# A change to a kernel

A Trainium2 kernel in Tile for eight cores. Each change is traced through the code before it is run; then its result is given, and at the end why.

## The inputs

From the reference program:

~~~python
kernel_name = 'mk_xattn_ffn_d1_seqx_r2_866993'
~~~

The reference program's inputs, by name, type and shape, before any split over the cores:

~~~text
x: bfloat16 [8, 512, 512]
ctx_1024: bfloat16 [8, 77, 512]
L0_xattn_Wq: bfloat16 [512, 512]
L0_xattn_bq: bfloat16 [512]
L0_xattn_Wk: bfloat16 [512, 512]
L0_xattn_bk: bfloat16 [512]
L0_xattn_Wv: bfloat16 [512, 512]
L0_xattn_bv: bfloat16 [512]
L0_ffn_W_qkv: bfloat16 [512, 1536]
L0_ffn_b_qkv: bfloat16 [1536]
L0_ffn_W_gate: bfloat16 [512, 8]
L0_ffn_b_gate: bfloat16 [8]
L0_ffn_W_experts: bfloat16 [8, 512, 512]
L0_ffn_b_experts: bfloat16 [8, 512]
~~~

## The kernel

This version passes the check below. Lines that stand in the diff are not repeated here, as marked.

~~~python
import concourse.bass as bass
from concourse import mybir
from concourse.libnrt import (
    PhysicalAddress,
    get_dma_mask_from_physical,
    logical_to_physical_core_id,
)
from concourse.masks import make_identity
BF = mybir.dt.bfloat16
F32 = mybir.dt.float32
ACT = mybir.ActivationFunctionType
OP = mybir.AluOpType
AX = mybir.AxisListType
ENG = mybir.EngineType
GROUP = [list(range(8))]
CORES = ("core_a", "core_b", "hbm")
D, S, E, H, NE = 512, 512, 77, 16, 8
# ... lines 18 to 23 stand in the diff
    x_d = ins["x"][0]
    ext_d = ins["ctx_1024"][0]
    def wt(ap):
        return ap.rearrange("(t p) f -> p t f", p=128)
    with (
        tc.sbuf_pool(name="const", bufs=1) as cst,
        tc.sbuf_pool(name="wts", bufs=1) as wp,
        tc.sbuf_pool(name="act", bufs=1) as ap_,
        tc.sbuf_pool(name="work", bufs=2) as wk,
        tc.sbuf_pool(name="es", bufs=3) as esp,
    ):
        x = ap_.tile([128, 4, D], BF, name="x")
        xr = wt(x_d)
        for t in range(4):
            (nc.sync if t % 2 == 0 else nc.scalar).dma_start(out=x[:, t, :], in_=xr[:, t, :])
        wq = wp.tile([128, 4, D], BF, name="wq")
        wkk = wp.tile([128, 4, D], BF, name="wkk")
        ext = wp.tile([E, D], BF, name="ext")
        wv = wp.tile([128, 4, D], BF, name="wv")
        wqkv = wp.tile([128, 4, 3 * D], BF, name="wqkv")
        wg = wp.tile([128, 4, NE], BF, name="wg")
        we = wp.tile([128, NE, 4, D], BF, name="we")
        rows = wp.tile([12, 128], BF, name="rows")
        bvb = cst.tile([128, D], BF, name="bvb")
        bv2b = cst.tile([128, D], BF, name="bv2b")
        bgb = cst.tile([128, NE], BF, name="bgb")
        bex = cst.tile([NE, D], BF, name="bex")
        nc.scalar.dma_start(out=wkk[:], in_=wt(ins["L0_xattn_Wk"][:, :]))
        nc.sync.dma_start(out=wq[:], in_=wt(ins["L0_xattn_Wq"][:, :]))
        nc.sync.dma_start(out=ext[:], in_=ext_d)
        nc.sync.dma_start(out=rows[0:4, :], in_=ins["L0_xattn_bq"][:].rearrange("(a b) -> a b", b=128))
        nc.sync.dma_start(out=rows[4:12, :], in_=ins["L0_ffn_b_qkv"][0 : 2 * D].rearrange("(a b) -> a b", b=128))
        nc.sync.dma_start(out=bvb[:], in_=ins["L0_xattn_bv"][:].partition_broadcast(128))
        nc.sync.dma_start(out=wv[:], in_=wt(ins["L0_xattn_Wv"][:, :]))
        nc.sync.dma_start(out=wg[:], in_=wt(ins["L0_ffn_W_gate"][:, :]))
        nc.sync.dma_start(out=bgb[:], in_=ins["L0_ffn_b_gate"][:].partition_broadcast(128))
        wqkv_d = wt(ins["L0_ffn_W_qkv"][:, :])
        for j in (2, 0, 1):
            nc.sync.dma_start(out=wqkv[:, :, j * D : (j + 1) * D], in_=wqkv_d[:, :, j * D : (j + 1) * D])
        nc.sync.dma_start(out=bv2b[:], in_=ins["L0_ffn_b_qkv"][2 * D : 3 * D].partition_broadcast(128))
# ... lines 64 to 270 stand in the diff
                        nc.tensor.matmul(
                            sc[:, j, :], k2T[32 * j : 32 * j + 32, g, kt * 128 : (kt + 1) * 128],
                            q2T[32 * j : 32 * j + 32, g, :], start=True, stop=True,
# ... lines 274 to 326 stand in the diff
~~~

## The check

Each version is built for the chip and then run in the instruction-level simulator with its race detector on. The run must end, and the outputs must be finite and agree with the reference within bounds. A version can fail by a data race, a semaphore race, a deadlock, NaN or inf, wrong values, a read of memory that it has not written, or a refusal by the build. The simulator fills memory that was never written with NaN and refuses most reads of bytes that still belong to an earlier tile. Tile gives a tile its slot at its first write; tiles of one tag take their slots in the order in which the code first writes them, while other ready work may be reordered; a deadlock over slots is found when the kernel is built. The race detector takes semaphore waits and drains, with what follows from them, as order. Queue order serves between TensorE's matmuls and transposes, except in the row-tile case below; on another engine it does not order a compute instruction's write after an earlier compute instruction's read, whatever the distance. It also counts as data races, when nothing orders them, two engines on one PSUM bank and 32-partition quadrant, reads included; two matmuls from different row tiles of one tiling mode into one bank and quadrant; and two Pool instructions in which different Q7 cores both read or both write the same 16 partitions, the cores being counted from each operand's start partition. A wait on an engine's compute instruction covers its earlier compute instructions. Most reads of SBUF or PSUM bytes last written under another tensor's name are refused, padding included.

## Change 1, to the kernel above

~~~diff
--- before.py
+++ after.py
@@ -18,6 +18,34 @@
 EPS = 1e-5
 def input_shard_spec():
     return {"x": (CORES, None, None), "ctx_1024": (CORES, None, None)}
+BOUND = 60.0
+def fallback(tc, nc, psum, wk, att, q2T, k2T, vaug, blk, ident, scale):
+    qm = wk.tile([128, 128], BF, name="fqm", bufs=1)
+    mx = wk.tile([128, 1], F32, name="fmx", bufs=1)
+    pr = wk.tile([128, S], BF, name="fpr", bufs=1)
+    pT = wk.tile([128, 4, 128], BF, name="fpT", bufs=1)
+    ri = wk.tile([128, 1], F32, name="fri", bufs=1)
+    with tc.For_i(0, 4, 1) as qt, tc.For_i(0, 4, 1) as g:
+        for j in range(4):
+            sc = psum.tile([128, S], F32, name="fsc", tag="sc")
+            tp = psum.tile([128, 4, 128], BF, name="ftp", tag="po0")
+            po = psum.tile([128, 33], F32, name="fpo", tag="po1")
+            nc.vector.tensor_scalar(qm[:], q2T[:, bass.ds(g, 1), bass.ds(qt * 128, 128)].squeeze(1), blk[:, j : j + 1], None, OP.mult)
+            nc.tensor.matmul(sc[:], qm[:], k2T[:, bass.ds(g, 1), :].squeeze(1), start=True, stop=True)
+            nc.vector.tensor_reduce(mx[:], sc[:], axis=AX.X, op=OP.max)
+            nc.vector.tensor_scalar(mx[:], mx[:], -scale, None, OP.mult)
+            nc.scalar.activation(pr[:], sc[:], ACT.Exp, bias=mx[:], scale=scale)
+            for kt in range(4):
+                nc.tensor.transpose(tp[:, kt, :], pr[:, kt * 128 : (kt + 1) * 128], ident[:])
+            nc.vector.tensor_copy(pT[:], tp[:])
+            for kt in range(4):
+                nc.tensor.matmul(
+                    po[:], pT[:, kt, :], vaug[:, kt, bass.ds(g * 4 + j, 1), :].squeeze(1), start=(kt == 0), stop=(kt == 3)
+                )
+            nc.vector.reciprocal(ri[:], po[:, 32:33])
+            nc.vector.tensor_scalar(
+                att[:, bass.ds(qt, 1), bass.ds(g * 128 + j * 32, 32)].squeeze(1), po[:, 0:32], ri[:], None, OP.mult
+            )
 def kernel(tc, ins, outs):
     nc = tc.nc
     out = outs[0]
@@ -64,207 +92,374 @@
         nc.sync.dma_start(out=bex[:], in_=ins["L0_ffn_b_experts"][:, :])
         for e in range(NE):
             nc.sync.dma_start(out=we[:, e], in_=wt(ins["L0_ffn_W_experts"][e]))
+        zt = cst.tile([128, S], BF, name="zt")
+        nc.vector.memset(zt[:], 0.0)
+        epst = cst.tile([128, 1], F32, name="epst")
+        nc.vector.memset(epst[:], EPS)
         ident = cst.tile([128, 128], BF, name="ident")
         make_identity(nc, ident[:])
-        epst = cst.tile([128, 1], F32, name="epst")
-        nc.vector.memset(epst[:], EPS)
         iota8 = cst.tile([128, NE], F32, name="iota8")
         nc.gpsimd.iota(iota8[:], pattern=[[1, NE]], base=0, channel_multiplier=0, allow_small_or_imprecise_dtypes=True)
+        blk = cst.tile([128, 4], F32, name="blk")
+        nc.gpsimd.memset(blk[:], 1.0)
+        nc.gpsimd.affine_select(
+            out=blk[:], in_=blk[:], pattern=[[-32, 4]], base=0, channel_multiplier=1, compare_op=OP.is_ge, fill=0.0
+        )
+        nc.gpsimd.affine_select(
+            out=blk[:], in_=blk[:], pattern=[[32, 4]], base=31, channel_multiplier=-1, compare_op=OP.is_ge, fill=0.0
+        )
+        ones = cst.tile([128, 1], F32, name="ones")
+        nc.gpsimd.memset(ones[:], 1.0)
         vaug = ap_.tile([128, 4, H, 33], BF, name="vaug")
         nc.gpsimd.memset(vaug[:], 1.0)
-        def layernorm(src, dst, nm, psp):
-            st = wk.tile([128, 4, 6], F32, name=nm + "st")
-            mv = wk.tile([128, 4, 2], F32, name=nm + "mv")
-            rs = wk.tile([128, 4], F32, name=nm + "rs")
-            dT = ap_.tile([128, 4, S], BF, name=nm + "T")
-            for t in range(4):
-                nc.vector.bn_stats(st[:, t, :], src[:, t, :])
-                nc.vector.bn_aggr(mv[:, t, :], st[:, t, :])
-                nc.scalar.activation(rs[:, t : t + 1], mv[:, t, 1:2], ACT.Ln, bias=epst[:])
-                nc.scalar.activation(rs[:, t : t + 1], rs[:, t : t + 1], ACT.Exp, scale=-0.5)
-                nc.vector.tensor_scalar(
-                    dst[:, t, :], src[:, t, :], mv[:, t, 0:1], rs[:, t : t + 1], OP.subtract, OP.mult
-                )
-                tp = psp.tile([128, 4, 128], BF, name="tp", tag="tp", bufs=2)
-                for c in range(4):
-                    nc.tensor.transpose(tp[:, c, :], dst[:, t, c * 128 : (c + 1) * 128], ident[:])
-                if t % 2 == 0:
-                    nc.scalar.copy(dT[:, :, t * 128 : (t + 1) * 128], tp[:])
-                else:
-                    nc.vector.tensor_copy(dT[:, :, t * 128 : (t + 1) * 128], tp[:])
-            return dT
+        dmy = cst.tile([128, 1], F32, name="dmy")
         xb = ap_.tile([128, 4, D], BF, name="xb", tag="xb")
         x1 = ap_.tile([128, 4, D], BF, name="x1")
-        h = ap_.tile([128, 4, D], BF, name="h")
+        h = ap_.tile([128, 4, D], BF, name="h", tag="h")
+        hT = ap_.tile([128, 4, S], BF, name="hT")
         h2 = ap_.tile([128, 4, D], BF, name="h2")
-        with tc.psum_pool(name="psA", bufs=1) as psA:
-            bT = cst.tile([128, 12], F32, name="bT")
-            tpb = psA.tile([128, 12], BF, name="tpb", tag="tp", bufs=2)
-            nc.tensor.transpose(tpb[:], rows[:], ident[:12, :12])
-            nc.vector.tensor_copy(bT[:], tpb[:])
-            wkT = wp.tile([128, 4, D], BF, name="wkT")
-            extT = wp.tile([128, 4, E], BF, name="extT")
-            for hh in range(4):
-                tp = psA.tile([128, 4, 128], BF, name="tp", tag="tp", bufs=2)
+        h2T = ap_.tile([128, 4, S], BF, name="h2T")
+        x1b = ap_.tile([128, 4, D], BF, name="x1b", tag="xb")
+        att = ap_.tile([128, 4, D], BF, name="att", tag="vtok")
+        q2T = ap_.tile([128, 4, S], BF, name="q2T", tag="qT")
+        k2T = ap_.tile([128, 4, S], BF, name="k2T", tag="h")
+        hs = ap_.tile([128, NE, 4, S], BF, name="hs")
+        cb = ap_.tile([128, NE, S], BF, name="cb")
+        cT = wk.tile([NE, 4, 128], BF, name="cT", bufs=1)
+        flag = wk.tile([1, 1], mybir.dt.int32, name="flag", bufs=1)
+        with tc.manual_schedule(engines={ENG.PE, ENG.Activation, ENG.DVE}):
+            with tc.psum_pool(name="psA", bufs=1) as psA:
+                def tpt():
+                    return psA.tile([128, 4, 128], BF, name="tp", tag="tp", bufs=2)
+                def mmt():
+                    return psA.tile([128, S], F32, name="mm", tag="mm", bufs=4)
+                nc.scalar.activation(dmy[:], epst[:], ACT.Sqrt)
+                wu = mmt()
+                for i in range(9):
+                    nc.tensor.matmul(wu[:], zt[:, :128], zt[:], start=True, stop=True)
+                st = wk.tile([128, 4, 6], F32, name="st", bufs=1)
+                mv = wk.tile([128, 4, 2], F32, name="mv", bufs=1)
+                sd = wk.tile([128, 4], F32, name="sd", bufs=1)
+                rs = wk.tile([128, 4], F32, name="rs", bufs=1)
+                wkT = wp.tile([128, 4, D], BF, name="wkT")
+                extT = wp.tile([128, 4, E], BF, name="extT")
+                bT = cst.tile([128, 12], F32, name="bT")
+                def stats(t):
+                    nc.vector.bn_stats(st[:, t, :], x[:, t, :])
+                    nc.vector.bn_aggr(mv[:, t, :], st[:, t, :])
+                    nc.scalar.activation(sd[:, t : t + 1], mv[:, t, 1:2], ACT.Sqrt, bias=epst[:])
+                def norm(t):
+                    nc.vector.reciprocal(rs[:, t : t + 1], sd[:, t : t + 1])
+                    nc.vector.tensor_scalar(
+                        h[:, t, :], x[:, t, :], mv[:, t, 0:1], rs[:, t : t + 1], OP.subtract, OP.mult
+                    )
+                def transp(src, dstT, t):
+                    tp = tpt()
+                    for c in range(4):
+                        nc.tensor.transpose(tp[:, c, :], src[:, t, c * 128 : (c + 1) * 128], ident[:])
+                    nc.scalar.copy(dstT[:, :, t * 128 : (t + 1) * 128], tp[:])
+                def wk_tr(hh):
+                    tp = tpt()
+                    for a in range(4):
+                        nc.tensor.transpose(tp[:, a, :], wkk[:, a, hh * 128 : (hh + 1) * 128], ident[:])
+                    nc.scalar.copy(wkT[:, hh, :], tp[:].rearrange("p a b -> p (a b)"))
+                stats(0)
+                stats(1)
+                norm(0)
+                transp(h, hT, 0)
+                stats(2)
+                norm(1)
+                transp(h, hT, 1)
+                stats(3)
+                nc.scalar.activation(dmy[:], sd[:, 3:4], ACT.Exp, scale=0.0)
+                norm(2)
+                transp(h, hT, 2)
+                norm(3)
+                transp(h, hT, 3)
+                tpb = psA.tile([128, 12], BF, name="tpb", tag="tp", bufs=2)
+                nc.tensor.transpose(tpb[:], rows[:], ident[:12, :12])
+                nc.vector.tensor_copy(bT[:], tpb[:])
+                wk_tr(0)
+                kx = wk.tile([128, 4, E], BF, name="kx", bufs=1)
+                qT = ap_.tile([128, 4, S], BF, name="qT", tag="qT")
+                for c in range(4):
+                    pq = mmt()
+                    for a in range(4):
+                        nc.tensor.matmul(
+                            pq[:], wq[:, a, c * 128 : (c + 1) * 128], hT[:, a, :], start=(a == 0), stop=(a == 3)
+                        )
+                    nc.vector.tensor_scalar(qT[:, c, :], pq[:], bT[:, c : c + 1], None, OP.add)
+                    if c < 3:
+                        wk_tr(c + 1)
+                    if c == 1:
+                        tp = tpt()
+                        for a in range(4):
+                            nc.tensor.transpose(tp[:, a, :E], ext[:, a * 128 : (a + 1) * 128], ident[:E, :E])
+                        nc.scalar.copy(extT[:], tp[:, :, :E])
+                    if c == 2:
+                        pk = psA.tile([128, 4, E], F32, name="pk", tag="mm", bufs=4)
+                        for hh in range(4):
+                            for a in range(4):
+                                nc.tensor.matmul(
+                                    pk[:, hh, :], wkk[:, a, hh * 128 : (hh + 1) * 128], extT[:, a, :],
+                                    start=(a == 0), stop=(a == 3),
+                                )
+                        nc.scalar.copy(kx[:], pk[:])
+                vext = wk.tile([E, D], BF, name="vext", bufs=1)
+                vtok = ap_.tile([128, 4, D], BF, name="vtok", tag="vtok")
+                pe_ = mmt()
                 for a in range(4):
-                    nc.tensor.transpose(tp[:, a, :], wkk[:, a, hh * 128 : (hh + 1) * 128], ident[:])
-                nc.scalar.copy(wkT[:, hh, :], tp[:].rearrange("p a b -> p (a b)"))
-            tp = psA.tile([128, 4, 128], BF, name="tp", tag="tp", bufs=2)
-            for a in range(4):
-                nc.tensor.transpose(tp[:, a, :E], ext[:, a * 128 : (a + 1) * 128], ident[:E, :E])
-            nc.scalar.copy(extT[:], tp[:, :, :E])
-            hT = layernorm(x, h, "h", psA)
-            for t in range(4):
-                nc.gpsimd.tensor_tensor(xb[:, t, :], x[:, t, :], bvb[:], OP.add)
-            kx = wk.tile([128, 4, E], BF, name="kx", bufs=1)
-            pk = psA.tile([128, 4, E], F32, name="pk", tag="mm", bufs=4)
-            for hh in range(4):
-                for a in range(4):
-                    nc.tensor.matmul(
-                        pk[:, hh, :], wkk[:, a, hh * 128 : (hh + 1) * 128], extT[:, a, :], start=(a == 0), stop=(a == 3)
-                    )
-            nc.vector.tensor_copy(kx[:], pk[:])
-            qT = ap_.tile([128, 4, S], BF, name="qT", tag="qT")
-            for c in range(4):
-                pq = psA.tile([128, S], F32, name="pq", tag="mm", bufs=4)
-                for a in range(4):
-                    nc.tensor.matmul(
-                        pq[:], wq[:, a, c * 128 : (c + 1) * 128], hT[:, a, :], start=(a == 0), stop=(a == 3)
-                    )
-                if c % 2 == 0:
-                    nc.scalar.activation(qT[:, c, :], pq[:], ACT.Identity, bias=bT[:, c : c + 1])
-                else:
-                    nc.vector.tensor_scalar(qT[:, c, :], pq[:], bT[:, c : c + 1], None, OP.add)
-            ps_s = psA.tile([128, 4, E], F32, name="ps_s", tag="ss", bufs=1)
-            sself = wk.tile([128, 4], F32, name="sself", bufs=1)
-            for t in range(4):
-                pp = psA.tile([128, D], F32, name="pp", tag="mm", bufs=4)
-                for hh in range(4):
-                    lw = qT[:, hh, t * 128 : (t + 1) * 128]
-                    nc.tensor.matmul(pp[:], lw, wkT[:, hh, :], start=(hh == 0), stop=(hh == 3))
-                    nc.tensor.matmul(ps_s[:, t, :], lw, kx[:, hh, :], start=(hh == 0), stop=(hh == 3))
-                jk = wk.tile([128, D], BF, name="jk")
-                nc.vector.tensor_tensor_reduce(
-                    out=jk[:], in0=pp[:], in1=h[:, t, :], op0=OP.mult, op1=OP.add, scale=1.0, scalar=0.0,
-                    accum_out=sself[:, t : t + 1],
-                )
-            nm = wk.tile([128, 4], F32, name="nm", bufs=1)
-            nc.vector.tensor_reduce(nm[:], ps_s[:], axis=AX.X, op=OP.max)
-            nc.vector.tensor_tensor(nm[:], nm[:], sself[:], OP.max)
-            e0 = wk.tile([128, 4], F32, name="e0", bufs=1)
-            nc.vector.tensor_tensor(e0[:], sself[:], nm[:], OP.subtract)
-            nc.vector.tensor_scalar(nm[:], nm[:], -1.0, None, OP.mult)
-            nc.scalar.activation(e0[:], e0[:], ACT.Exp)
-            ee = wk.tile([128, 4, E], BF, name="ee", bufs=1)
-            ssum = wk.tile([128, 4], F32, name="ssum", bufs=1)
-            for t in range(4):
-                nc.scalar.activation(
-                    ee[:, t, :], ps_s[:, t, :], ACT.Exp, bias=nm[:, t : t + 1], accum_out=ssum[:, t : t + 1]
-                )
-            rr = wk.tile([128, 4], F32, name="rr", bufs=1)
-            nc.vector.tensor_tensor(ssum[:], ssum[:], e0[:], OP.add)
-            nc.vector.reciprocal(rr[:], ssum[:])
-            eT = wk.tile([E, 4, 128], BF, name="eT", bufs=1)
-            tp = psA.tile([128, 4, 128], BF, name="tp", tag="tp", bufs=2)
-            for t in range(4):
-                nc.tensor.transpose(tp[:E, t, :], ee[:, t, :], ident[:])
-            nc.scalar.copy(eT[:], tp[:E])
-            dg = wk.tile([128, 4, 128], BF, name="dg", bufs=1)
-            for t in range(4):
-                nc.vector.tensor_scalar(dg[:, t, :], ident[:], e0[:, t : t + 1], None, OP.mult)
-            zT = ap_.tile([128, 4, S], BF, name="zT", tag="zT")
-            for c in range(4):
-                pz = psA.tile([128, S], F32, name="pz", tag="mm", bufs=4)
-                nc.tensor.matmul(
-                    pz[:], ext[:, c * 128 : (c + 1) * 128], eT[:].rearrange("e t s -> e (t s)"),
-                    start=True, stop=False, skip_group_check=True,
-                )
-                for t in range(4):
-                    nc.tensor.matmul(
-                        pz[:, t * 128 : (t + 1) * 128], h[:, t, c * 128 : (c + 1) * 128], dg[:, t, :],
-                        start=False, stop=(t == 3), skip_group_check=True,
-                    )
-                if c % 2 == 0:
-                    nc.scalar.copy(zT[:, c, :], pz[:])
-                else:
-                    nc.vector.tensor_copy(zT[:, c, :], pz[:])
-            for t in range(4):
-                px = psA.tile([128, D], F32, name="px", tag="mm", bufs=4)
-                for c in range(4):
-                    nc.tensor.matmul(
-                        px[:], zT[:, c, t * 128 : (t + 1) * 128], wv[:, c, :], start=(c == 0), stop=(c == 3)
-                    )
-                nc.vector.scalar_tensor_tensor(x1[:, t, :], px[:], rr[:, t : t + 1], xb[:, t, :], OP.mult, OP.add)
-            h2T = layernorm(x1, h2, "g", psA)
-            x1b = ap_.tile([128, 4, D], BF, name="x1b", tag="xb")
-            for t in range(4):
-                nc.gpsimd.tensor_tensor(x1b[:, t, :], x1[:, t, :], bv2b[:], OP.add)
-            pg = psA.tile([128, 4, NE], F32, name="pg", tag="ss", bufs=1)
-            for t in range(4):
-                pv = psA.tile([128, D], F32, name="pv", tag="mm", bufs=4)
-                for a in range(4):
-                    lw = h2T[:, a, t * 128 : (t + 1) * 128]
-                    nc.tensor.matmul(pv[:], lw, wqkv[:, a, 2 * D :], start=(a == 0), stop=(a == 3))
-                    nc.tensor.matmul(pg[:, t, :], lw, wg[:, a, :], start=(a == 0), stop=(a == 3))
-                nc.scalar.copy(vaug[:, t, :, 0:32], pv[:].rearrange("p (h d) -> p h d", d=32))
-            lg = wk.tile([128, 4, NE], F32, name="lg", bufs=1)
-            nc.vector.tensor_tensor(lg[:], pg[:], bgb[:].unsqueeze(1).to_broadcast([128, 4, NE]), OP.add)
+                    nc.tensor.matmul(pe_[:E, :], extT[:, a, :], wv[:, a, :], start=(a == 0), stop=(a == 3))
+                nc.scalar.copy(vext[:], pe_[:E, :])
+                ps_s = psA.tile([128, 4, E], F32, name="ps_s", tag="ss", bufs=1)
+                sself = wk.tile([128, 4], F32, name="sself", bufs=1)
+                mx = wk.tile([128, 4], F32, name="mx", bufs=1)
+                for t in range(4):
+                    pp = mmt()
+                    for hh in range(4):
+                        lw = qT[:, hh, t * 128 : (t + 1) * 128]
+                        nc.tensor.matmul(ps_s[:, t, :], lw, kx[:, hh, :], start=(hh == 0), stop=(hh == 3))
+                        nc.tensor.matmul(pp[:], lw, wkT[:, hh, :], start=(hh == 0), stop=(hh == 3))
+                    jk = wk.tile([128, D], BF, name="jk")
+                    nc.vector.tensor_reduce(mx[:, t : t + 1], ps_s[:, t, :], axis=AX.X, op=OP.max)
+                    nc.vector.tensor_tensor_reduce(
+                        out=jk[:], in0=pp[:], in1=h[:, t, :], op0=OP.mult, op1=OP.add, scale=1.0, scalar=0.0,
+                        accum_out=sself[:, t : t + 1],
+                    )
+                def v_tok(t):
+                    pv = mmt()
+                    for a in range(4):
+                        nc.tensor.matmul(
+                            pv[:], hT[:, a, t * 128 : (t + 1) * 128], wv[:, a, :], start=(a == 0), stop=(a == 3)
+                        )
+                    return pv
+                nm = wk.tile([128, 4], F32, name="nm", bufs=1)
+                e0 = wk.tile([128, 4], F32, name="e0", bufs=1)
+                ee = wk.tile([128, 4, E], BF, name="ee", bufs=1)
+                ssum = wk.tile([128, 4], F32, name="ssum", bufs=1)
+                rr = wk.tile([128, 4], F32, name="rr", bufs=1)
+                dg = wk.tile([128, 4, 128], BF, name="dg", bufs=1)
+                eT = wk.tile([E, 4, 128], BF, name="eT", bufs=1)
+                nc.vector.tensor_tensor(mx[:], mx[:], sself[:], OP.max)
+                nc.vector.tensor_scalar(nm[:], mx[:], -1.0, None, OP.mult)
+                nc.vector.tensor_tensor(e0[:], sself[:], mx[:], OP.subtract)
+                pv = v_tok(0)
+                nc.scalar.copy(vtok[:, 0, :], pv[:])
+                pv1 = v_tok(1)
+                for t in range(4):
+                    nc.scalar.activation(
+                        ee[:, t, :], ps_s[:, t, :], ACT.Exp, bias=nm[:, t : t + 1], accum_out=ssum[:, t : t + 1]
+                    )
+                nc.scalar.activation(e0[:], e0[:], ACT.Exp)
+                nc.scalar.activation(dmy[:], e0[:, 3:4], ACT.Sqrt)
+                nc.scalar.copy(vtok[:, 1, :], pv1[:])
+                pv2 = v_tok(2)
+                tp = tpt()
+                for t in range(4):
+                    nc.tensor.transpose(tp[:E, t, :], ee[:, t, :], ident[:])
+                for t in range(4):
+                    nc.vector.tensor_scalar(dg[:, t, :], ident[:], e0[:, t : t + 1], None, OP.mult)
+                nc.vector.tensor_copy(eT[:], tp[:E])
+                nc.scalar.copy(vtok[:, 2, :], pv2[:])
+                pv3 = v_tok(3)
+                nc.scalar.copy(vtok[:, 3, :], pv3[:])
+                nc.vector.tensor_tensor(ssum[:], ssum[:], e0[:], OP.add)
+                nc.vector.reciprocal(rr[:], ssum[:])
+                xs = wk.tile([128, 4], F32, name="xs", bufs=1)
+                sq = wk.tile([128, 4], F32, name="sq", bufs=1)
+                pg = psA.tile([128, 4, NE], F32, name="pg", tag="ss", bufs=1)
+                for t in range(4):
+                    nc.gpsimd.tensor_tensor(xb[:, t, :], x[:, t, :], bvb[:], OP.add)
+                def x1_mm(t):
+                    px = mmt()
+                    nc.tensor.matmul(px[:], dg[:, t, :], vtok[:, t, :], start=True, stop=False)
+                    nc.tensor.matmul(px[:], eT[:, t, :], vext[:], start=False, stop=True)
+                    return px
+                def x1_stat(t, px):
+                    nc.vector.scalar_tensor_tensor(
+                        x1[:, t, :], px[:], rr[:, t : t + 1], xb[:, t, :], OP.mult, OP.add,
+                        accum_out=xs[:, t : t + 1],
+                    )
+                    nc.vector.tensor_scalar(xs[:, t : t + 1], xs[:, t : t + 1], -1.0 / D, None, OP.mult)
+                    jk = wk.tile([128, D], BF, name="jk")
+                    nc.scalar.activation(
+                        jk[:], x1[:, t, :], ACT.Square, bias=xs[:, t : t + 1], accum_out=sq[:, t : t + 1]
+                    )
+                    nc.scalar.activation(sq[:, t : t + 1], sq[:, t : t + 1], ACT.Sqrt, bias=epst[:], scale=1.0 / D)
+                def x1_norm(t):
+                    nc.vector.reciprocal(rs[:, t : t + 1], sq[:, t : t + 1])
+                    nc.vector.tensor_scalar(
+                        h2[:, t, :], x1[:, t, :], xs[:, t : t + 1], rs[:, t : t + 1], OP.add, OP.mult
+                    )
+                def v_mm(t):
+                    pv = mmt()
+                    for a in range(4):
+                        lw = h2T[:, a, t * 128 : (t + 1) * 128]
+                        nc.tensor.matmul(pg[:, t, :], lw, wg[:, a, :], start=(a == 0), stop=(a == 3))
+                        nc.tensor.matmul(pv[:], lw, wqkv[:, a, 2 * D :], start=(a == 0), stop=(a == 3))
+                    return pv
+                def v_ev(t, pv, eng):
+                    src = pv[:].rearrange("p (h d) -> p h d", d=32)
+                    if eng is nc.scalar:
+                        eng.copy(vaug[:, t, :, 0:32], src)
+                    else:
+                        eng.tensor_copy(vaug[:, t, :, 0:32], src)
+                px = [x1_mm(t) for t in range(3)]
+                x1_stat(0, px[0])
+                px.append(x1_mm(3))
+                x1_stat(1, px[1])
+                x1_norm(0)
+                transp(h2, h2T, 0)
+                x1_stat(2, px[2])
+                x1_norm(1)
+                transp(h2, h2T, 1)
+                pv0 = v_mm(0)
+                x1_stat(3, px[3])
+                nc.scalar.activation(dmy[:], sq[:, 3:4], ACT.Exp, scale=0.0)
+                x1_norm(2)
+                transp(h2, h2T, 2)
+                pv1 = v_mm(1)
+                x1_norm(3)
+                transp(h2, h2T, 3)
+                v_ev(0, pv0, nc.vector)
+                pv2 = v_mm(2)
+                v_ev(1, pv1, nc.scalar)
+                for t in range(4):
+                    nc.gpsimd.tensor_tensor(x1b[:, t, :], x1[:, t, :], bv2b[:], OP.add)
+                def qk_mm(pool, c, j):
+                    pq = pool.tile([128, S], F32, name="pq2", tag="mm" if pool is psA else "pm", bufs=4 if pool is psA else 2)
+                    return pq, [
+                        (
+                            lambda a=a: nc.tensor.matmul(
+                                pq[:], wqkv[:, a, j * D + c * 128 : j * D + (c + 1) * 128], h2T[:, a, :],
+                                start=(a == 0), stop=(a == 3),
+                            )
+                        )
+                        for a in range(4)
+                    ]
+                mq = wk.tile([128, 2, 4], F32, name="mq", bufs=1)
+                def qk_ev(pq, c, j):
+                    dst = (q2T, k2T)[j]
+                    nc.vector.tensor_scalar(dst[:, c, :], pq[:], bT[:, 4 + 4 * j + c : 5 + 4 * j + c], None, OP.add)
+                def qk_abs(c, j):
+                    nc.vector.tensor_reduce(
+                        mq[:, j, c : c + 1], (q2T, k2T)[j][:, c, :], axis=AX.X, op=OP.max, apply_absolute_value=True
+                    )
+                for j in (1, 0):
+                    pq, fs = qk_mm(psA, 0, j)
+                    for f in fs:
+                        f()
+                    qk_ev(pq, 0, j)
+                pv3 = v_mm(3)
+                v_ev(2, pv2, nc.scalar)
+                v_ev(3, pv3, nc.vector)
+                lg = wk.tile([128, 4, NE], F32, name="lg", bufs=1)
+                nc.vector.tensor_tensor(lg[:], pg[:], bgb[:].unsqueeze(1).to_broadcast([128, 4, NE]), OP.add)
             m8 = wk.tile([128, 4, NE], F32, name="m8", bufs=1)
             i8 = wk.tile([128, 4, NE], mybir.dt.uint32, name="i8", bufs=1)
+            i8f = wk.tile([128, 4, 2], F32, name="i8f", bufs=1)
+            ge = wk.tile([128, 4, NE], F32, name="ge", bufs=1)
+            gs = wk.tile([128, 4], F32, name="gs", bufs=1)
+            k0 = wk.tile([128, 4, NE], F32, name="k0", bufs=1)
+            k1 = wk.tile([128, 4, NE], F32, name="k1", bufs=1)
+            comb = wk.tile([128, 4, NE], BF, name="comb", bufs=1)
             for t in range(4):
                 nc.vector.max(m8[:, t, :], lg[:, t, :])
+            nc.vector.tensor_tensor(ge[:], lg[:], m8[:, :, 0:1].to_broadcast([128, 4, NE]), OP.subtract)
+            for t in range(4):
                 nc.vector.max_index(i8[:, t, :], m8[:, t, :], lg[:, t, :])
-            i8f = wk.tile([128, 4, 2], F32, name="i8f", bufs=1)
             nc.vector.tensor_copy(i8f[:], i8[:, :, 0:2])
-            ge = wk.tile([128, 4, NE], F32, name="ge", bufs=1)
-            gs = wk.tile([128, 4], F32, name="gs", bufs=1)
-            nc.vector.tensor_tensor(ge[:], lg[:], m8[:, :, 0:1].to_broadcast([128, 4, NE]), OP.subtract)
-            nc.scalar.activation(ge[:], ge[:], ACT.Exp)
-            nc.vector.tensor_reduce(gs[:], ge[:], axis=AX.X, op=OP.add)
-            nc.vector.reciprocal(gs[:], gs[:])
-            k0 = wk.tile([128, 4, NE], F32, name="k0", bufs=1)
-            k1 = wk.tile([128, 4, NE], F32, name="k1", bufs=1)
             iob = iota8[:].unsqueeze(1).to_broadcast([128, 4, NE])
             nc.vector.tensor_tensor(k0[:], iob, i8f[:, :, 0:1].to_broadcast([128, 4, NE]), OP.is_equal)
             nc.vector.tensor_tensor(k1[:], iob, i8f[:, :, 1:2].to_broadcast([128, 4, NE]), OP.is_equal)
             nc.vector.tensor_tensor(k0[:], k0[:], k1[:], OP.add)
-            nc.vector.tensor_tensor(k0[:], k0[:], ge[:], OP.mult)
-            comb = wk.tile([128, 4, NE], BF, name="comb", bufs=1)
-            nc.vector.tensor_tensor(comb[:], k0[:], gs[:].unsqueeze(2).to_broadcast([128, 4, NE]), OP.mult)
-            cT = wk.tile([NE, 4, 128], BF, name="cT", bufs=1)
-            tp = psA.tile([128, 4, 128], BF, name="tp", tag="tp", bufs=2)
-            for t in range(4):
-                nc.tensor.transpose(tp[:NE, t, :], comb[:, t, :], ident[:])
-            nc.vector.tensor_copy(cT[:], tp[:NE])
-            cdram = nc.dram_tensor("cdram", [NE, S], BF)
-            nc.sync.dma_start(out=cdram[:, :], in_=cT[:].rearrange("e t s -> e (t s)"))
-            cb = ap_.tile([128, NE, S], BF, name="cb")
-            nc.sync.dma_start(
-                out=cb[:], in_=cdram[:, :].rearrange("e s -> (e s)").partition_broadcast(128).rearrange("p (e s) -> p e s", e=NE)
-            )
-            q2T = ap_.tile([128, 4, S], BF, name="q2T", tag="qT")
-            k2T = ap_.tile([128, 4, S], BF, name="k2T", tag="zT")
-            for c in range(4):
-                for j, dst in ((1, k2T), (0, q2T)):
-                    pq = psA.tile([128, S], F32, name="pq2", tag="mm", bufs=4)
-                    for a in range(4):
+            def gate_exp():
+                nc.scalar.activation(ge[:], ge[:], ACT.Exp)
+            def gate_rest(pool):
+                nc.vector.tensor_reduce(gs[:], ge[:], axis=AX.X, op=OP.add)
+                nc.vector.reciprocal(gs[:], gs[:])
+                nc.vector.tensor_tensor(k0[:], k0[:], ge[:], OP.mult)
+                nc.vector.tensor_tensor(comb[:], k0[:], gs[:].unsqueeze(2).to_broadcast([128, 4, NE]), OP.mult)
+                tp = pool.tile([128, 4, 128], BF, name="ctp", tag="pm", bufs=2)
+                for t in range(4):
+                    nc.tensor.transpose(tp[:NE, t, :], comb[:, t, :], ident[:])
+                nc.vector.tensor_copy(cT[:], tp[:NE])
+                cdram = nc.dram_tensor("cdram", [NE, S], BF)
+                nc.sync.dma_start(out=cdram[:, :], in_=cT[:].rearrange("e t s -> e (t s)"))
+                nc.sync.dma_start(
+                    out=cb[:],
+                    in_=cdram[:, :].rearrange("e s -> (e s)").partition_broadcast(128).rearrange("p (e s) -> p e s", e=NE),
+                )
+            def hs_ev(e):
+                nc.vector.tensor_tensor(hs[:, e], h2T[:], cb[:, e, :].unsqueeze(1).to_broadcast([128, 4, S]), OP.mult)
+            recv = [ap_.tile([128, 8, D], BF, name=f"recv{t}") for t in range(4)]
+            stage = [ap_.tile([128, D], BF, name=f"stage{t}") for t in range(4)]
+            scale = 1.0 / (32.0**0.5)
+            with tc.psum_pool(name="psB", bufs=1, reuse_waits="tile") as psB:
+                state = {"pm": {}}
+                def moe_pm(t):
+                    if t not in state["pm"]:
+                        state["pm"][t] = psB.tile([128, D], F32, name="pm", tag="pm", bufs=2)
+                    return state["pm"][t]
+                def moe_ops(t, lo=0, hi=D):
+                    def bias():
+                        nc.tensor.matmul(moe_pm(t)[:, lo:hi], cT[:, t, :], bex[:, lo:hi], start=True, stop=False)
+                    def mm(e, a):
                         nc.tensor.matmul(
-                            pq[:], wqkv[:, a, j * D + c * 128 : j * D + (c + 1) * 128], h2T[:, a, :],
-                            start=(a == 0), stop=(a == 3),
-                        )
-                    nc.vector.tensor_scalar(dst[:, c, :], pq[:], bT[:, 4 + 4 * j + c : 5 + 4 * j + c], None, OP.add)
-        hs = ap_.tile([128, NE, 4, S], BF, name="hs")
-        for e in range(NE):
-            nc.vector.tensor_tensor(
-                hs[:, e], h2T[:], cb[:, e, :].unsqueeze(1).to_broadcast([128, 4, S]), OP.mult
-            )
-        att = ap_.tile([128, 4, D], BF, name="att")
-        recv = [ap_.tile([128, 8, D], BF, name=f"recv{t}") for t in range(4)]
-        stage = [ap_.tile([128, D], BF, name=f"stage{t}") for t in range(4)]
-        with tc.psum_pool(name="psB", bufs=1, reuse_waits="tile") as psB:
-            for g in range(4):
-                po = [psB.tile([128, 2, 4, 33], F32, name=f"po{i}", tag=f"po{i}") for i in range(2)]
-                for kt in range(4):
+                            moe_pm(t)[:, lo:hi], hs[:, e, a, t * 128 : (t + 1) * 128], we[:, e, a, lo:hi],
+                            start=False, stop=(e == NE - 1 and a == 3),
+                        )
+                    return [bias] + [(lambda e=e, a=a: mm(e, a)) for e in range(NE) for a in range(4)]
+                fill = []
+                for c in range(1, 4):
+                    for j in (1, 0):
+                        def start(c=c, j=j):
+                            state["pq"], state["fs"] = qk_mm(psB, c, j)
+                            state["fs"][0]()
+                        def last(c=c, j=j):
+                            state["fs"][3]()
+                            qk_ev(state["pq"], c, j)
+                        fill += [start, lambda: state["fs"][1](), lambda: state["fs"][2](), last]
+                fill += moe_ops(0) + moe_ops(1)
+                done = [0]
+                def filler(n):
+                    for f in fill[done[0] : done[0] + n]:
+                        f()
+                    done[0] = min(len(fill), done[0] + n)
+                def guard():
+                    mp = wk.tile([128, 4], F32, name="mp", bufs=1)
+                    mp4 = wk.tile([128, 4, 4], F32, name="mp4", bufs=1)
+                    nc.vector.tensor_tensor(mp[:], mq[:, 0, :], mq[:, 1, :], OP.mult)
+                    nc.vector.tensor_tensor(
+                        mp4[:], mp[:].unsqueeze(2).to_broadcast([128, 4, 4]),
+                        blk[:].unsqueeze(1).to_broadcast([128, 4, 4]), OP.mult,
+                    )
+                    pb = psB.tile([1, 16], F32, name="pb", tag="sc")
+                    nc.tensor.matmul(pb[:], ones[:], mp4[:].rearrange("p a b -> p (a b)"), start=True, stop=True)
+                    fl = wk.tile([1, 1], F32, name="fl", bufs=1)
+                    nc.vector.tensor_reduce(fl[:], pb[:], axis=AX.X, op=OP.max)
+                    nc.vector.tensor_scalar(flag[:], fl[:], BOUND / scale, None, OP.is_le)
+                po = None
+                units = [(g, kt) for g in range(4) for kt in range(4)]
+                pend = None
+                FILL = [4] * 4 + [5] * 12
+                def av(g, kt, es, po, j0, j1):
+                    for j in range(j0, j1):
+                        for qt in range(4):
+                            nc.tensor.matmul(
+                                po[qt // 2][:, qt % 2, j, :], es[:, j, qt * 128 : (qt + 1) * 128],
+                                vaug[:, kt, 4 * g + j, :],
+                                start=(kt == 0 and j == 0 and qt % 2 == 0), stop=(kt == 3), skip_group_check=True,
+                            )
+                def po_ev(g, po):
+                    for i in range(2):
+                        ri = wk.tile([128, 2, 4], F32, name="ri")
+                        nc.vector.reciprocal(ri[:], po[i][:, :, :, 32])
+                        nc.vector.tensor_tensor(
+                            att[:, 2 * i : 2 * i + 2, g * 128 : (g + 1) * 128].rearrange("p u (j d) -> p u j d", d=32),
+                            po[i][:, :, :, 0:32], ri[:].unsqueeze(3).to_broadcast([128, 2, 4, 32]), OP.mult,
+                        )
+                for r, (g, kt) in enumerate(units):
                     sc = psB.tile([128, 4, S], F32, name="sc", tag="sc")
                     es = esp.tile([128, 4, S], BF, name="es")
                     for j in range(4):
@@ -274,53 +469,70 @@
                         )
                     for u in range(2):
                         nc.scalar.activation(
-                            es[:, 2 * u : 2 * u + 2, :], sc[:, 2 * u : 2 * u + 2, :], ACT.Exp, scale=1.0 / (32.0**0.5)
-                        )
-                    for j in range(4):
-                        for qt in range(4):
-                            nc.tensor.matmul(
-                                po[qt // 2][:, qt % 2, j, :], es[:, j, qt * 128 : (qt + 1) * 128], vaug[:, kt, 4 * g + j, :],
-                                start=(kt == 0 and j == 0 and qt % 2 == 0), stop=(kt == 3), skip_group_check=True,
-                            )
-                for i in range(2):
-                    ri = wk.tile([128, 2, 4], F32, name="ri")
-                    nc.vector.reciprocal(ri[:], po[i][:, :, :, 32])
-                    for u in range(2):
-                        nc.vector.tensor_tensor(
-                            att[:, 2 * i + u, g * 128 : (g + 1) * 128].rearrange("p (j d) -> p j d", d=32),
-                            po[i][:, u, :, 0:32], ri[:, u, :].unsqueeze(2).to_broadcast([128, 4, 32]), OP.mult,
-                        )
-            with tc.collective(replica_groups=GROUP, shared_outs=[r[:] for r in recv], sems=4) as cc:
-                for t in range(4):
-                    y1 = wk.tile([128, D], BF, name="y1")
-                    nc.gpsimd.tensor_tensor(y1[:], att[:, t, :], x1b[:, t, :], OP.add)
-                    pm = psB.tile([128, D], F32, name="pm", tag="pm", bufs=2)
-                    nc.tensor.matmul(pm[:], cT[:, t, :], bex[:], start=True, stop=False)
-                    for e in range(NE):
-                        for a in range(4):
-                            nc.tensor.matmul(
-                                pm[:], hs[:, e, a, t * 128 : (t + 1) * 128], we[:, e, a, :],
-                                start=False, stop=(e == NE - 1 and a == 3),
-                            )
-                    nc.vector.tensor_tensor(stage[t][:], pm[:], y1[:], OP.add)
-                    rows_t = out[:, t * 128 : (t + 1) * 128, :].rearrange("r p d -> p r d")
-                    for arm in tc.SwitchCoreId([ENG.Pool, ENG.SP], n=256):
-                        me = arm.logical % 8
-                        dst = logical_to_physical_core_id(arm.logical - me, arm.node_id_4, trn_type="TRN2")
-                        if me:
-                            pa = PhysicalAddress.from_phys(dst, node_id=arm.node_id_4)
-                            cc.remote_dma(
-                                recv[t][:, me, :], stage[t][:], remote_sem=cc.sems[t], pid=pa.pnc, routing_id=pa.rid,
-                                dma_engine_mask=get_dma_mask_from_physical(arm.pa.phys, dst),
-                            )
+                            es[:, 2 * u : 2 * u + 2, :], sc[:, 2 * u : 2 * u + 2, :], ACT.Exp, scale=scale
+                        )
+                    if r == 0:
+                        gate_exp()
+                    if pend:
+                        av(*pend, 2, 4)
+                        if pend[1] == 3:
+                            po_ev(pend[0], pend[3])
+                    if kt == 0:
+                        po = [psB.tile([128, 2, 4, 33], F32, name=f"po{i}", tag=f"po{i}") for i in range(2)]
+                    filler(FILL[r])
+                    if r == 0:
+                        gate_rest(psB)
+                    if 4 <= r < 12:
+                        hs_ev(r - 4)
+                        qk_abs((r - 4) // 2, r % 2)
+                    av(g, kt, es, po, 0, 2)
+                    pend = (g, kt, es, po)
+                av(*pend, 2, 4)
+                po_ev(pend[0], pend[3])
+                guard()
+                with tc.collective(replica_groups=GROUP, shared_outs=[r[:] for r in recv], sems=5) as cc:
+                    def send(i, t, lo, hi):
+                        nc.vector.tensor_tensor(stage[t][:, lo:hi], moe_pm(t)[:, lo:hi], x1b[:, t, lo:hi], OP.add)
+                        rows_t = out[:, t * 128 : (t + 1) * 128, lo:hi].rearrange("r p d -> p r d")
+                        for arm in tc.SwitchCoreId([ENG.Pool, ENG.SP], n=256):
+                            me = arm.logical % 8
+                            dst = logical_to_physical_core_id(arm.logical - me, arm.node_id_4, trn_type="TRN2")
+                            if me:
+                                pa = PhysicalAddress.from_phys(dst, node_id=arm.node_id_4)
+                                cc.remote_dma(
+                                    recv[t][:, me, lo:hi], stage[t][:, lo:hi], remote_sem=cc.sems[i], pid=pa.pnc,
+                                    routing_id=pa.rid, dma_engine_mask=get_dma_mask_from_physical(arm.pa.phys, dst),
+                                )
+                            else:
+                                cc.wait_entry_barrier(synchronizes=[recv[t][:, :, lo:hi]])
+                                n = sum(
+                                    get_dma_mask_from_physical(
+                                        logical_to_physical_core_id(arm.logical + r, arm.node_id_4, trn_type="TRN2"), dst
+                                    ).bit_count()
+                                    for r in range(1, 8)
+                                )
+                                nc.sync.dma_start(out=rows_t[:, 0, :], in_=stage[t][:, lo:hi])
+                                cc.wait_inc(cc.sems[i], n, acquire=[recv[t][:, :, lo:hi]])
+                                nc.sync.dma_start(out=rows_t[:, 1:, :], in_=recv[t][:, 1:, lo:hi])
+                    safe = nc.values_load(
+                        flag[:], min_val=0, max_val=1,
+                        skip_runtime_bounds_check_because="the flag is the result of a comparison",
+                    )
+                    with tc.If(safe < 1):
+                        fallback(tc, nc, psB, wk, att, q2T, k2T, vaug, blk, ident, scale)
+                    for t in range(4):
+                        nc.gpsimd.tensor_tensor(x1b[:, t, :], att[:, t, :], x1b[:, t, :], OP.add)
+                    filler(len(fill))
+                    for t in range(4):
+                        if t < 2:
+                            send(t, t, 0, D)
+                        elif t == 2:
+                            for f in moe_ops(2):
+                                f()
+                            send(2, 2, 0, D)
                         else:
-                            cc.wait_entry_barrier(synchronizes=[recv[t][:]])
-                            n = sum(
-                                get_dma_mask_from_physical(
-                                    logical_to_physical_core_id(arm.logical + r, arm.node_id_4, trn_type="TRN2"), dst
-                                ).bit_count()
-                                for r in range(1, 8)
-                            )
-                            nc.sync.dma_start(out=rows_t[:, 0, :], in_=stage[t][:])
-                            cc.wait_inc(cc.sems[t], n, acquire=[recv[t][:]])
-                            nc.sync.dma_start(out=rows_t[:, 1:, :], in_=recv[t][:, 1:, :])
+                            for k, (lo, hi) in enumerate(((0, D // 2), (D // 2, D))):
+                                state["pm"].pop(3, None)
+                                for f in moe_ops(3, lo, hi):
+                                    f()
+                                send(3 + k, 3, lo, hi)
~~~

### Trace

1. Hunks in order.
 - Hunk 1 adds `fallback`: PSUM tags `sc`, `po0`, `po1`, work tiles `fqm`..`fri`, two `For_i` loops.
 - Hunk 2 adds `zt`, `blk`, `ones`, `dmy`. It drops the `layernorm` helper, `zT` and `gT`, newly shares tags (`h`/`k2T`, `vtok`/`att`; `qT`/`q2T` and `xb`/`x1b` were shared before), and puts PE, ACT and DVE under `manual_schedule`.
 - The rest of hunk 2 rewrites phase A (`tp`, `mm`, `ss`) and moves `gate_exp`, `gate_rest`, `hs` and, through `fill`, `filler`, `FILL`, the q/k chunks 1 to 3 and MoE matmuls into attention.
 - Hunk 3 has the unit loop, `guard`, the `If`, five semaphores and sends with tile 3 in halves.

2. PSUM space. psA: `tp` 2 banks, `mm` 4, `ss` 1, so 7. psB: `sc` is 4 × 512 × 4 = 8 KiB, 4 banks; `po0` and `po1` are 2 × 4 × 33 × 4 = 1056 bytes, one bank each; `pm` 2. The total is 8, which fits.

3. SBUF growth. `zT`, `y1` and a separate `att` slot go (about 10 KiB, with `vtok` taking 4 back). `zt`, `vext`, `fpr`, `fpT` and small tiles add about 4.3 KiB. The total does not grow.

4. Do the shared tags wait in a circle? `k2T` is first written by `qk_ev(pq, 0, 1)`. The last reader of `h` is `tensor_tensor_reduce` with `in1=h[:, t, :]`, before it in code. `q2T` comes after the `lw` reads of `qT`; `att` comes after `x1_mm` read `vtok`; `x1b` comes after `x1_stat(3)` read `xb`. Each later owner follows every earlier reader.

5. `mm` has 4 slots. `px` 0 to 2 and `px` 3 take four; `pv0` is the next and needs `px[0]` free, whose reader `x1_stat(0, px[0])` stands earlier. `pv1` needs `px[1]`, `pv2` needs `px[2]`, the j=1 chunk needs `px[3]`, j=0 needs `pv0` (read by `v_ev(0, pv0, nc.vector)` before), and `pv3` needs `pv1`, read by `v_ev(1, pv1, nc.scalar)` before. No cycle.

6. Accumulation bits. `pg[:, t, :]` shares a bank over t, and a new `start=True` clears the bank's bits. Each t's group is complete before the next begins, and the Trainium skill's PSUM page says that only bits are cleared, not data. `ps_s` behaves alike. In `x1_mm` the two matmuls form one group in its own bank. Nothing is lost.

7. `fill` counted. For c in 1..3 and j in (1, 0), four items each: 24. Then `moe_ops(0)`: one bias and 8 × 4 = 32 matmuls, 33; `moe_ops(1)`: 33. `FILL = [4] * 4 + [5] * 12`. Cumulative items after r: r0 4, r3 16, r4 21, r5 26, r6 31, r7 36, r8 41, r9 46, r10 51, r11 56.

8. Are q/k chunks in time? Chunk 1 ends at r=1 and is used from r=4. Chunk 2 ends at r=3 and is used from r=8. Chunk 3 ends at item 24, in r=5, and is used from r=12. `qk_abs((r - 4) // 2, r % 2)` reads chunk 1 at r=6, chunk 3 at r=10. All are written first.

9. Is each `hs[:, e]` written before a MoE matmul reads it? Writer: `hs_ev(r - 4)` under `if 4 <= r < 12`, which stands after `filler(FILL[r])` in the same trip. So expert e is written at the end part of trip e + 4, and matmuls emitted by the filler of trip r may read only e ≤ r − 5. Matmul number k reads e = k // 4, a = k % 4.
 - r=5: MoE items up to 26 − 24 = 2: bias and k=0, expert 0. Written at r=4.
 - r=6: 7 items, k up to 5, expert 1. Written at r=5.
 - r=7: 12 items, k up to 10, expert 2. Written at r=6.
 - r=8: 17 items, k up to 15, expert 3. Written at r=7.
 - r=9: 22 items, k = 16 to 20. k=20 is expert 5, a=0. The limit is expert 4: `hs_ev(5)` is called later in this same trip.

10. Could anything else put data in `hs[:, 5, 0, 0:128]` by then? `hs` is allocated as `ap_.tile([128, NE, 4, S], BF, name="hs")`, under no shared tag, and the only writer is `nc.vector.tensor_tensor(hs[:, e], ...)` in `hs_ev`. In the earlier version all eight were written before the loop; that loop is removed. So the matmul `hs[:, e, a, t * 128 : (t + 1) * 128]` at e=5 precedes its producer in code. Tile derives dependencies from the order in which accesses are traced, so the later DVE write becomes a write-after-read that waits for the matmul; it is not a producer for it. The order is fixed the wrong way, so this is no race.

11. The same occurs at r=10: k = 21 to 25, where k=24 and 25 read expert 6 before `hs_ev(6)`. At r=11: k = 26 to 30, where k=28 to 30 read expert 7 before `hs_ev(7)`. With r=12 all experts are written. So six matmuls for row tile 0 read bytes with no writer. The simulator's fill there is NaN, which the accumulation would carry through `moe_pm(0)` to `stage[0]`.

12. Remaining places. The `pm` tag: `ctp` comes after the first q/k chunk, each with a DVE reader before the slot is needed twice over; `moe_pm(0)` and `moe_pm(1)` take the two slots, freed by `send(0)` and `send(1)`, which stand before `moe_ops(2)` and its half-tile successors. `blk`: partition − 32j ≥ 0 and 31 + 32j − partition ≥ 0, the right block mask. `guard` uses `sc` after its last unit, reading `mq`, all eight columns of which are written by r=11. `fallback` writes `fsc`, `ftp`, `fpo` before reading them, and `vaug` is fully set. In tile 3 each half reads only columns its own matmuls wrote. Semaphore indices are 0, 1, 2, 3, 4 for `sems=5`.

13. Weighing. No slot cycle or space refusal appeared. The filler runs one expert ahead of `hs_ev` from trip 9, certain on every schedule, and lies before any output leaves. The NaN in the sum is a consequence of this read, so the first fault is the read itself. The forecast is failure by a read of `hs[:, 5]` that was never written.

Verdict before the run: it reads memory that it has not written, or goes out of bounds (chance of passing: 3 in 100).

### Result

The version read memory that it had not written, or went out of bounds.

~~~text
concourse.bass_interp.WorkerFailure: Worker process crashed during simulation: 1 (exit code 1), 2 (exit code 1), 3 (exit code 1), 4 (exit code 1), 5 (exit code 1), 6 (exit code 1), 7 (exit code 1), 8 (exit code 1)
Worker 1 raised RuntimeError: Attempt to read data for sbuf tensor hs_178 (id: 37) accessed memory that's uninitialized
(The other workers' errors are in this exception's `raised`, and on stderr.)
~~~

## Trying a fix

Steps 9 to 11 found it: the tensor `hs_178` of the message is the tile `hs`. In trips 9 to 11 `filler(FILL[r])` reads expert r − 4 ahead of `hs_ev(r - 4)`. That write has to precede the filler, so it moves there and `FILL` stays.

~~~diff
--- before.py
+++ after.py
@@ -480,9 +480,10 @@
                     if kt == 0:
                         po = [psB.tile([128, 2, 4, 33], F32, name=f"po{i}", tag=f"po{i}") for i in range(2)]
+                    if 4 <= r < 12:
+                        hs_ev(r - 4)
                     filler(FILL[r])
                     if r == 0:
                         gate_rest(psB)
                     if 4 <= r < 12:
-                        hs_ev(r - 4)
                         qk_abs((r - 4) // 2, r % 2)
                     av(g, kt, es, po, 0, 2)
~~~

In trip r the filler may now read experts up to r − 4. The matmuls reach expert 5 in trip 9, 6 in trip 10 and 7 in trip 11, which is exactly that limit. `hs_ev(0)` needs only `h2T` and `cb`, both produced earlier, so no wait circle arises, and no tile is added. The remaining risk is a fault in the guard, the `If` or the sends that the early crash hid. Chance of passing: 84 in 100.

The patched version passed the check.

The run confirms that `hs_ev(r - 4)` ahead of `filler(FILL[r])` cures the fault, and that no second fault lay behind it in the check; the patched version was not run on a chip. `FILL` and the interleaving stay. On the Vector queue the `qk_ev` calls of trips 4 and 5 now stand behind that trip's multiply. A `FILL` with cumulative counts of at most 45, 49 and 53 after trips 9 to 11 would also serve.

## Why change 1 failed

A write later in the traced code cannot supply an earlier read: it is recorded as a write after that read and waits for it. That rule follows from the code order and Tile's tracking by access history; the message supplies the refusal. Before the change a separate loop wrote all eight experts ahead of every MoE matmul. A chip would be harmed: six matmuls would use whatever bytes lay in `hs`, not the scaled activations (not run).

The trace in hindsight. Step 9 decided it, and its counts hold; step 11's six matmuls recount as 1, 2 and 3 in trips 9, 10 and 11. Step 10 rightly closed the question of another writer. The message settles that the refusal comes at the read of `hs`, as step 13 had it, and not at a later NaN. The pass of the patched version also bears out, for the simulator, the slot, space and bank checks in steps 2 to 6 and 12.

To carry over. When work is spread over loop trips through a counted filler list, run the cumulative count against the trip that writes each operand, including the order of the two calls inside one trip.
